# A change to a kernel

A Trainium2 kernel in raw Bass. Each change is traced through the code before it is run; then its result is given, and at the end why.

## The inputs

From the reference program:

~~~python
kernel_name = 'mk_early_fusion_d1_tok_img1024_r4_d589b7'
~~~

The reference program's inputs, by name, type and shape:

~~~text
x: float32 [32, 96, 96, 3]
txt: float32 [32, 128, 256]
L0_tok_W: float32 [256, 768]
L0_tok_b: float32 [256]
L0_attn_W_Q: float32 [256, 256]
L0_attn_W_K: float32 [256, 256]
L0_attn_W_V: float32 [256, 256]
L0_ffn_g_info: float32 [12, 2, 256]
L0_ffn_W_qkv: float32 [256, 768]
L0_ffn_W_proj: float32 [256, 256]
L0_ffn_b_proj: float32 [256]
~~~

## The kernel

This version passes the check below. Parts that the changes do not touch are left out, as marked.

~~~python
from contextlib import ExitStack
import concourse.bass as bass
from concourse import mybir
F32 = mybir.dt.float32
F16 = mybir.dt.float16
ALU = mybir.AluOpType
ACT = mybir.ActivationFunctionType
AX_X = mybir.AxisListType.X
B, D = 32, 256
NTOK, NTXT = 36, 128
T = NTOK + NTXT
PATCH = 768
H, DH, REG = 16, 16, 5
P = 128
TAIL = T - P
GAP = 64
PT = GAP + TAIL
NPAIR = B // 2
TQ = T + REG
QTAIL = TQ - P
KC = D // P
NE = B * NTOK // P
KE = PATCH // P
# ... lines 24 to 30 left out
C_ID, C_M0, C_MT, C_BB, C_OB = 0, 128, 256, 420, 548
C_REGBIG, C_NREG, C_REG, C_HALF = 612, 653, 694, 735
C_END = 737
def need(eng, sem, count):
    if not isinstance(count, int) or count > 0:
        eng.wait_ge(sem, count)
def upto(count, most):
    return min(count, most) if isinstance(count, int) else count
# ... lines 39 to 44 stand in the diff
                    emit(n, n % unroll, n // unroll)
            else:
                emit(t * unroll + (u - lag), (u - lag) % unroll, t + (u - lag) // unroll)
    for step in range(first, loop_from):
        one(step, None, 0)
    with eng.Fori(loop_from // unroll, loop_to // unroll) as t:
        for u in range(unroll):
            one(None, t, u)
    for step in range(loop_to, last):
        one(step, None, 0)
def fusion_program(nc, xt, txt, w_tok, b_tok, a_wqt, a_wkt, a_wv, f_wqkv, f_wqt, f_g, f_wp, f_bp, consts, consts16, out):
    scratch = {
        "h_tok": nc.dram_tensor("h_tok", (B * NTOK, D), F32).ap(),
        "q": nc.dram_tensor("q_split", (H, 2, DH, B, TQ), F16).ap(),
        "k": nc.dram_tensor("k_split", (H, 2, DH, B, T), F16).ap(),
        "sim": nc.dram_tensor("sim_parts", (2, H, B * T), F32).ap(),
        "cls": nc.dram_tensor("class_rows", (4, B * T), F16).ap(),
    }
    with ExitStack() as whole:
        def sb(name, shape, dt=F32, ctx=whole):
            return ctx.enter_context(nc.sbuf_tensor(name, shape, dt))
        con = sb("con", [P, C_END])
        ident16 = sb("ident16", [P, P], F16)
        h0 = sb("h0", [P, B, D])
        ht = sb("ht", [P, NPAIR, D])
        x2t = sb("x2t", [P, KC, B * T])
        wv2 = sb("wv2", [P, KC, D])
        wp = sb("wp", [P, KC, D])
        bp = sb("bp", [P, D])
        ident = con[:, C_ID:C_ID + P]
# ... lines 75 to 77 left out
def first_phase(nc, keep, scratch, xt, txt, w_tok, b_tok, a_wqt, a_wkt, a_wv, f_wqkv, f_wqt, f_g, f_wp, f_bp, consts):
    con, ident16, ident, h0, ht, x2t, wv2, wp, bp = keep
    with ExitStack() as ctx:
        def sb(name, shape, dt=F32):
            return ctx.enter_context(nc.sbuf_tensor(name, shape, dt))
        def sem(name):
            return ctx.enter_context(nc.semaphore(name))
        wt = sb("wt", [P, KE, D])
        bt = sb("bt", [P, D])
        wqt, wkt, wv = (sb(n, [P, KC, D]) for n in ("wqt", "wkt", "wv"))
        wqk = sb("wqk", [P, KC, D])
        wqk2 = sb("wqk2", [P, KC, 2 * D])
        wqt2 = sb("wqt2", [P, KC, D])
        gcol = sb("gcol", [P, KC])
        gsq = sb("gsq", [P, KC])
        gss = sb("gss", [P, KC])
        grn = sb("grn", [P, KC])
        gn = sb("gn", [P, KC])
        gblk = sb("gblk", [P, KC, H])
        wg = sb("wg", [P, KC, 32])
        mhalf = sb("mhalf", [P, 3])
        xi = [sb(f"xi{j}", [P, KE, P]) for j in range(3)]
        he = [sb(f"he{j}", [P, D]) for j in range(3)]
        st1, st2 = sb("st1", [P, 3, 6]), sb("st2", [P, 3, 6])
        mv1, mv2 = sb("mv1", [P, 3, 2]), sb("mv2", [P, 3, 2])
        ve1, ve2 = sb("ve1", [P, 3]), sb("ve2", [P, 3])
        rs1, rs2 = sb("rs1", [P, 3]), sb("rs2", [P, 3])
# ... lines 105 to 120 left out
            return ctx.enter_context(nc.psum_tensor(name, shape, F32))
        pT = ps("pT", [P, 2, 512])
        pP = ps("pP", [P, 2, 512])
# ... lines 124 to 130 stand in the diff
                 "wg_done wg_ready id16_ready st1_done mv1_done ve1_done rs1_done x1_ready t1_done x1t_ready qt_done qt_ready "
                 "v_done v_ready s_done sm_done nm_ready p_ready sum_added rsum_ready pt_done pts_ready pv_done h1_done "
                 "st2_done mv2_done ve2_done rs2_done x2_ready t2_done x2t_ready q_done q_hi q_lo q_dup k_done k_hi k_lo "
                 "sim_done sim_evac dve_turn pool_turn sp_turn").split()
        s = {n: sem(n) for n in names}
        st_he = [sem(f"st_he{j}") for j in range(3)]
# ... lines 137 to 172 stand in the diff
                        sp.dma_start(h0[NTOK:P, bass.ds(n * 2 + b, 1), :],
                                     txt[bass.ds(n * 2 + b, 1), 0:P - NTOK, :].rearrange("b t d -> t b d")).then_inc(ld_h[k], 16)
                        sp.dma_start(ht[GAP * b:GAP * b + TAIL, bass.ds(n, 1), :],
                                     txt[bass.ds(n * 2 + b, 1), P - NTOK:NTXT, :].rearrange("b t d -> t b d")).then_inc(ld_h[k], 16)
                def store_q(n, k, half):
                    sp.wait_ge(s["q_dup"], 2 * n + 2)
                    for i, src in enumerate((qh, ql)):
                        for c in range(KC):
                            dst = scratch["q"][c * 8:c * 8 + 8, i, :, :, :].rearrange("h d b t -> h d (b t)")
                            sp.dma_start(dst[:, :, bass.ds(n * 2 * TQ, 2 * TQ)],
                                         src[k][:, c, :, :].rearrange("p b t -> p (b t)")).then_inc(st_q[k], 16)
                def store_k(n, k, half):
                    sp.wait_ge(s["k_lo"], n + 1)
                    for i, src in enumerate((kh, kl)):
                        for c in range(KC):
                            dst = scratch["k"][c * 8:c * 8 + 8, i, :, :, :].rearrange("h d b t -> h d (b t)")
                            sp.dma_start(dst[:, :, bass.ds(n * 2 * T, 2 * T)], src[k][:, c, :]).then_inc(st_k[k], 16)
                def store_sim(n, k, half):
                    sp.wait_ge(s["sim_evac"], n + 1)
                    sp.sem_inc(s["sp_turn"], 1)
# ... lines 193 to 199 stand in the diff
                    sp.wait_ge(st_k[j], 64 * NPAIR // 2)
                    sp.wait_ge(st_s[j], 32 * NPAIR // 2)
            @block.gpsimd
            def _(pool):
                for i, (t, value) in enumerate(((ht[32:64, :, :], 0.0), (p2[:, P:P + PT], 0.0), (mx[96:P, :], 0.0),
                                                (mv1[96:P, :, :], 0.0), (mv2[96:P, :, :], 0.0), (su[:, :], 1.0),
# ... lines 206 to 214 stand in the diff
                        pool.sem_inc(s["pool_turn"], 1)
                        pool.tensor_scalar(ve[:, :], mv[:, :, 1], EPS, 1.0, ALU.add, ALU.mult).then_inc(s[f"ve{i}_done"], 1)
                        pool.wait_ge(s[f"ve{i}_done"], n + 1)
                        pool.tensor_tensor(rs[:, :], ve[:, :], mhalf[:, :], ALU.pow).then_inc(s[f"rs{i}_done"], 1)
                        pool.wait_ge(s[f"rs{i}_done"], n + 1)
                    return emit
                def register_copies(n, k, half):
                    pool.wait_ge(s["q_lo"], n + 1)
                    pool.sem_inc(s["pool_turn"], 1)
                    for i, t in enumerate((qh[k], ql[k])):
                        t3 = t[:, :, :, :].rearrange("p c b t -> p (c b) t")
# ... lines 226 to 260 stand in the diff
                            w = PT if j == 2 else P
                            mm = pe.transpose(pT[:, c, j * P:j * P + w], x[0:w, j, c * P:(c + 1) * P], ident[0:w, 0:w])
                    mm.then_inc(s[done], 1)
                def t1(n, k, half):
                    pe.wait_ge(s["x1_ready"], 3 * n + 3)
                    need(pe, s["x2t_ready"], (n - 2) * 2)
                    transpose_in(x1, "t1_done")
                def t2(n, k, half):
                    pe.wait_ge(s["x2_ready"], 3 * n + 3)
                    need(pe, s["x1t_ready"], upto((n + 3) * 2, 2 * NPAIR))
# ... lines 271 to 276 stand in the diff
                                           x1t[k][:, c, :, :].rearrange("p b t -> p (b t)"), start=(c == 0), stop=(c == KC - 1))
                    mm.then_inc(s["qt_done"], 1)
                def rows_by(lhs, rhs, done):
                    for b in range(2):
                        for c in range(KC):
                            pe.matmul(pV[:, 0, b * D:(b + 1) * D], lhs(b, c, 0, P), rhs(c), start=(c == 0), stop=(c == KC - 1))
                    for b in range(2):
                        w = GAP if b == 0 else TAIL
                        for c in range(KC):
                            mm = pe.matmul(pV[GAP * b:GAP * b + w, 1, 0:D], lhs(b, c, P, w), rhs(c), start=(c == 0), stop=(c == KC - 1))
# ... lines 287 to 292 stand in the diff
                def scores(n, k, half):
                    pe.wait_ge(s["qt_ready"], n + 1)
                    need(pe, s["sm_done"], 3 * n)
                    flat = x1t[k][:, :, :, :].rearrange("p c b t -> p c (b t)")
                    for b in range(2):
                        for c in range(KC):
                            pe.matmul(pS[:, b * P:(b + 1) * P], qt[:, c, b * T:b * T + P], flat[:, c, b * T:b * T + P],
                                      start=(c == 0), stop=(c == KC - 1))
                    for b in range(2):
                        w = GAP if b == 0 else TAIL
                        for c in range(KC):
                            mm = pe.matmul(pS[GAP * b:GAP * b + w, 2 * P:2 * P + T], qt[:, c, b * T + P:b * T + P + w],
                                           flat[:, c, b * T:b * T + T], start=(c == 0), stop=(c == KC - 1))
                    mm.then_inc(s["s_done"], 1)
# ... lines 307 to 312 stand in the diff
                    pe.transpose(pR[0:PT, 2 * P + PT:2 * P + 2 * PT], p2[0:PT, P:P + PT], ident[0:PT, 0:PT]).then_inc(s["pt_done"], 1)
                def context(n, k, half):
                    pe.wait_ge(s["pts_ready"], (n + 1) * 2)
                    need(pe, s["v_ready"], upto((n + 2) * 2, 2 * NPAIR))
                    for b in range(2):
                        pe.matmul(pV[:, 0, b * D:(b + 1) * D], pts[:, b * P:(b + 1) * P], v0[k][:, b, :], start=True, stop=True)
                    for b in range(2):
                        w = GAP if b == 0 else TAIL
                        pe.matmul(pV[GAP * b:GAP * b + w, 1, 0:D], pts[:, 2 * P + GAP * b:2 * P + GAP * b + w], v0[k][:, b, :],
                                  start=True, stop=False, skip_group_check=True)
                    pe.matmul(pV[0:PT, 1, 0:D], ptt[0:PT, :], vt[k][0:PT, :], start=False, stop=True,
                              skip_group_check=True).then_inc(s["pv_done"], 1)
                def qk_columns(n, col, done):
                    for m in range(KC):
                        for c in range(KC):
                            mm = pe.matmul(pP[:, m, 0:2 * T], wqk2[:, c, col + m * P:col + (m + 1) * P],
                                           x2t[:, c, bass.ds(n * 2 * T, 2 * T)], start=(c == 0), stop=(c == KC - 1))
# ... lines 330 to 335 stand in the diff
                    pe.wait_ge(s["q_lo"], n + 1)
                    qk_columns(n, D, "k_done")
                def simparts(n, k, half):
                    pe.wait_ge(s["q_hi"], 2 * n + 2)
                    need(pe, s["pts_ready"], upto((n + 2) * 2, 2 * NPAIR))
                    for c in range(KC):
                        pe.matmul(pR[32:64, 0:2 * T], con[:, C_OB + 32 * c:C_OB + 32 * c + 32], qsq[:, c, :],
                                  start=(c == 0), stop=(c == KC - 1), skip_group_check=True)
# ... lines 344 to 356 stand in the diff
                    for b in range(2):
                        nc.scalar.activation(p0[:, b, :], sm[:, b * P:(b + 1) * P], ACT.Exp, bias=nm[:, b:b + 1],
                                             accum_out=su[:, b:b + 1]).then_inc(s["p_ready"], 1)
# ... lines 360 to 365 left out
                def qt_copy(n, k, half):
                    act.wait_ge(s["qt_done"], n + 1)
                    need(act, s["s_done"], n)
                    nc.scalar.activation(qt[:, :, :], pP[:, :, 0:2 * T], ACT.Copy).then_inc(s["qt_ready"], 1)
                def v_copy(n, k, half):
                    act.wait_ge(s["v_done"], n + 1)
                    nc.scalar.activation(v0[k][:, :, :].rearrange("p b d -> p (b d)"), pV[:, 0, :], ACT.Copy).then_inc(s["v_ready"], 1)
                    nc.scalar.activation(vt[k][0:PT, :], pV[0:PT, 1, 0:D], ACT.Copy).then_inc(s["v_ready"], 1)
                def x1t_copy(n, k, half):
                    act.wait_ge(s["t1_done"], n + 1)
                    need(act, s["s_done"], n - 1)
                    nc.scalar.activation(x1t[k][:, :, :, 0:P], pT[:, :, 0:2 * P].rearrange("p c (b t) -> p c b t", b=2),
                                         ACT.Copy).then_inc(s["x1t_ready"], 1)
                    nc.scalar.activation(x1t[k][:, :, :, P:T],
                                         pT[:, :, 2 * P:3 * P].rearrange("p c (b t) -> p c b t", b=2)[:, :, :, 0:TAIL],
                                         ACT.Copy).then_inc(s["x1t_ready"], 1)
                def q_high(n, k, half):
                    act.wait_ge(s["q_done"], n + 1)
                    need(act, st_q[k], half * 64)
                    need(act, s["sim_done"], n)
                    q4 = pP[:, :, 0:2 * T].rearrange("p c (b t) -> p c b t", b=2)
                    nc.scalar.activation(qsq[:, :, :], pP[:, :, 0:2 * T], ACT.Square).then_inc(s["q_hi"], 1)
                    nc.scalar.activation(qh[k][:, :, :, 0:T], q4, ACT.Copy, scale=0.25).then_inc(s["q_hi"], 1)
                def k_high(n, k, half):
                    act.wait_ge(s["k_done"], n + 1)
                    need(act, st_k[k], half * 64)
                    nc.scalar.activation(kh[k][:, :, :], pP[:, :, 0:2 * T], ACT.Copy).then_inc(s["k_hi"], 1)
                def sim_copy(n, k, half):
# ... lines 394 to 423 stand in the diff
                def width(j):
                    return PT if j == 2 else P
# ... lines 426 to 433 left out
                def normalise(n, x, mv, rs, ready):
                    for j in range(3):
                        w = width(j)
                        dve.tensor_scalar(x[0:w, j, :], rows(n, j), mv[0:w, j, 0:1], rs[0:w, j:j + 1],
                                          ALU.subtract, ALU.mult).then_inc(s[ready], 1)
                def stats1(n, k, half):
                    dve.wait_ge(ld_h[k], half * 96 + 96)
                    stats(n, st1, mv1, 1)
                def norm1(n, k, half):
                    dve.wait_ge(s["rs1_done"], n + 1)
                    need(dve, s["t1_done"], n)
                    normalise(n, x1, mv1, rs1, "x1_ready")
                def masks(n, k, half):
                    dve.wait_ge(s["s_done"], n + 1)
                    need(dve, s["p_ready"], 5 * n)
# ... lines 449 to 454 left out
                    dve.tensor_scalar(nm[:, :], mx[:, :], -1.0, None, ALU.mult).then_inc(s["nm_ready"], 1)
                def sums(n, k, half):
# ... lines 457 to 460 left out
                def pts_copy(n, k, half):
                    dve.wait_ge(s["pt_done"], n + 1)
                    need(dve, s["pv_done"], n)
                    dve.tensor_copy(pts[:, :], pR[:, 0:2 * P + PT]).then_inc(s["pts_ready"], 1)
                    dve.tensor_copy(ptt[0:PT, :], pR[0:PT, 2 * P + PT:2 * P + 2 * PT]).then_inc(s["pts_ready"], 1)
                def h1_stats2(n, k, half):
                    dve.wait_ge(s["pv_done"], n + 1)
                    dve.wait_ge(s["rsum_ready"], n + 1)
                    for j in range(3):
                        r = width(j)
                        src = pV[:, 0, j * D:(j + 1) * D] if j < 2 else pV[0:PT, 1, 0:D]
                        dve.scalar_tensor_tensor(out=rows(n, j), in0=src, scalar=rsum[0:r, j:j + 1], in1=rows(n, j),
                                                 op0=ALU.mult, op1=ALU.add).then_inc(s["h1_done"], 1)
                    dve.wait_ge(s["h1_done"], 3 * n + 3)
                    stats(n, st2, mv2, 2)
                def norm2(n, k, half):
                    dve.wait_ge(s["rs2_done"], n + 1)
                    need(dve, s["t2_done"], n)
                    normalise(n, x2, mv2, rs2, "x2_ready")
                def x2t_copy(n, k, half):
# ... lines 481 to 485 left out
                def q_low(n, k, half):
                    dve.wait_ge(s["q_hi"], 2 * n + 2)
                    q4 = pP[:, :, 0:2 * T].rearrange("p c (b t) -> p c b t", b=2)
                    dve.scalar_tensor_tensor(out=ql[k][:, :, :, 0:T], in0=q4, scalar=0.25, in1=qh[k][:, :, :, 0:T],
                                             op0=ALU.mult, op1=ALU.subtract).then_inc(s["q_lo"], 1)
# ... lines 491 to 497 stand in the diff
    con, ident16, ident, h0, ht, x2t, wv2, wp, bp = keep
    with ExitStack() as ctx:
        def sb(name, shape, dt=F32):
            return ctx.enter_context(nc.sbuf_tensor(name, shape, dt))
        def sem(name):
            return ctx.enter_context(nc.semaphore(name))
        def ps(name, shape):
            return ctx.enter_context(nc.psum_tensor(name, shape, F32))
        QW = H * TQ + 32
        qs = [sb(f"qs{j}", [P, QW], F16) for j in range(4)]
        ks = [sb(f"ks{j}", [P, H, KPAD], F16) for j in range(4)]
# ... lines 509 to 512 left out
        em = sb("em", [P, H, TQ])
        et = sb("et", [P, H // 2, TQ])
        xc = [sb(f"xc{j}", [P, KC, 2 * T]) for j in range(2)]
        vm = [sb(f"vm{j}", [P, H, 32]) for j in range(4)]
        vt = [sb(f"vt2_{j}", [P, H, 32]) for j in range(4)]
        os_ = sb("os", [P, 4, TQ])
        rd = sb("rd", [P, 2, H])
# ... lines 520 to 541 left out
        s = {n: sem(n) for n in names}
        ld_set = sem("ld_set")
        ld_sim, nrm_ready, class_step, ext_t, ext_b, st_class = (sem(m) for m in (
            "ld_sim", "nrm_ready", "class_step", "ext_transposed", "range_spread", "st_class"))
        ld_stack = [sem(f"ld_stack{j}") for j in range(4)]
        ld_shift = [sem(f"ld_shift{j}") for j in range(4)]
        ld_xc = [sem(f"ld_xc{j}") for j in range(2)]
        st_out = [sem(f"st_out{j}") for j in range(2)]
# ... lines 550 to 555 left out
        DVE_SETUP = 2 * 5
        LOOP = (8, 32)
        NSTEP = 36
        def tiles(group):
# ... lines 560 to 569 left out
        with nc.Block() as block:
            @block.gpsimd
            def _(pool):
# ... lines 573 to 579 left out
                for i, (t, value) in enumerate(blank):
                    pool.memset(t, value).then_inc(s["set_up"], 1)
                    pool.wait_ge(s["set_up"], i + 1)
# ... lines 583 to 594 left out
            def _(sp):
                for i, dst in enumerate((sq, num)):
                    sp.dma_start(dst.rearrange("p (h t) -> p h t", h=H),
                                 scratch["sim"][i, :, :].rearrange("h (p t) -> p h t", t=QUARTER)).then_inc(ld_sim, 16)
                def load_features(n, k):
                    q3 = qs[k][:, 0:H * TQ].rearrange("p (h t) -> p h t", h=H)
                    for r in range(2):
                        sp.dma_start(q3[32 * r:32 * r + 32, :, :],
                                     scratch["q"][:, :, :, bass.ds(n, 1), :].rearrange("h k d b t -> (k d) h (b t)")).then_inc(ld_stack[k], 16)
                    sp.dma_start(ks[k][0:32, :, 0:T],
                                 scratch["k"][:, :, :, bass.ds(n, 1), :].rearrange("h k d b t -> (k d) h (b t)")).then_inc(ld_stack[k], 16)
                    for r, i in ((32, 1), (48, 0)):
                        sp.dma_start(ks[k][r:r + 16, :, 0:T],
                                     scratch["k"][:, i, :, bass.ds(n, 1), :].rearrange("h d b t -> d h (b t)")).then_inc(ld_stack[k], 16)
                def load_classes(n, k):
                    q3 = qs[k][:, 0:H * TQ].rearrange("p (h t) -> p h t", h=H)
                    for i, dst in enumerate((q3[64:66, :, 0:T], ks[k][64:66, :, 0:T])):
                        row = scratch["cls"][2 * i:2 * i + 2, bass.ds(n * T, T)].rearrange("r (a t) -> r a t", a=1)
                        sp.dma_start(dst, row.broadcast_to([2, H, T])).then_inc(ld_stack[k], 16)
                def load_stack(n, k, half):
                    need(sp, s["b_done"], NG * (n - 3))
                    load_features(n, k)
                    load_classes(n, k)
                def load_xc(n, k, half):
# ... lines 619 to 621 left out
                    need(sp, s["v_done"], 3 * (p - 1))
                    sp.dma_start(xc[k // 2][:, :, :], x2t[:, :, bass.ds(p * 2 * T, 2 * T)]).then_inc(ld_xc[k // 2], 16)
                def load_shift(n, k, half):
                    sp.wait_ge(s["mt_evac"], 2 * n + 2)
                    q3 = qs[k][:, 0:H * TQ].rearrange("p (h t) -> p h t", h=H)
                    q4 = qs[k][:, 0:H * TQ].rearrange("p (g e t) -> p g e t", e=2, t=TQ)
# ... lines 628 to 638 left out
                        sp.dma_start(out[bass.ds(p * 2 + b, 1), P:T, :].rearrange("b t d -> t (b d)"),
                                     ot[pp][GAP * b:GAP * b + TAIL, 2, :]).then_inc(st_out[pp], 16)
                for n in range(3):
# ... lines 642 to 656 stand in the diff
                for j in range(2):
                    sp.wait_ge(st_out[j], 48 * NPAIR // 2)
            @block.tensor
            def _(pe):
                pe.wait_ge(class_step, 8)
                pe.transpose(p_ext[0:2, 0:P], ext[:, :], ident).then_inc(ext_t, 1)
# ... lines 663 to 665 left out
                pe.wait_ge(s["set_up"], SETUP)
                pe.wait_ge(s["dve_set_up"], DVE_SETUP)
                def logits(pD, group, n, k, rows, shifted):
                    for h, at, slot in tiles(group):
# ... lines 670 to 677 left out
                        mm = pe.matmul(pD[at:at + m, slot * w:(slot + 1) * w], lhs, rhs, start=True, stop=True)
                    return mm
# ... lines 680 to 693 left out
                def pv_group(a):
                    def emit(n, k, half):
# ... lines 696 to 704 left out
                        for q in range(4):
                            h = 4 * a + q
                            dst = pO[32 * q:32 * q + 32, a // 2, (a % 2) * TQ:(a % 2 + 1) * TQ]
                            mm = pe.matmul(dst, vt[k][:, h, :], et[:, h // 2, :], start=False, stop=True, skip_group_check=True)
                        mm.then_inc(s["pv_done"], 1)
                    return emit
                def max_rows(n, k, half):
# ... lines 712 to 717 left out
                    pe.transpose(pM16[0:8, P:2 * P], mh[k % 2][:, 16:24], ident16[:, :]).then_inc(s["mt_done"], 1)
                def c1_first(n, k, half):
# ... lines 720 to 722 left out
                    else:
                        pe.wait_ge(s["v_ready"], upto(6 * (pair_of(n, half, k) + 2), 6 * NPAIR))
                    need(pe, s["of_copied"], n)
                    for a in range(4):
                        mm = pe.transpose(pX[:, 0, a * P:(a + 1) * P], os_[:, a, 0:P], ident)
                    mm.then_inc(s["c1_done"], 1)
                def c1_tail(n, k, half):
                    pe.wait_ge(s["mt_evac"], upto(2 * n + 6, 2 * B))
                    pe.sem_inc(s["pe_turn"], 1)
                    for a in range(4):
                        mm = pe.transpose(pX[0:QTAIL, 1, a * P:(a + 1) * P], os_[:, a, P:TQ], ident)
                    mm.then_inc(s["c1_done"], 1)
                def c2(n, k, half):
                    pe.wait_ge(s["on_ready"], 2 * n + 2)
                    for c in range(KC):
                        pe.transpose(pX[:, 0, c * TQ:c * TQ + P], on[:, 0, c * P:(c + 1) * P], ident)
                        mm = pe.transpose(pX[:, 0, c * TQ + P:(c + 1) * TQ], on[0:QTAIL, 1, c * P:(c + 1) * P], ident[0:QTAIL, 0:QTAIL])
                    mm.then_inc(s["c2_done"], 1)
                def rows_of(part, lhs, w_, done):
                    for b in range(2) if part == 0 else (part - 1,):
                        w, t, at = (GAP if b == 0 else TAIL, P, GAP * b) if part == 0 else (P, 0, 0)
                        dst = pX[at:at + w, 1, 0:D] if part == 0 else pX[:, 0, b * D:(b + 1) * D]
                        for c in range(KC):
                            mm = pe.matmul(dst, lhs(b, c, t, w), w_[:, c, :], start=(c == 0), stop=(c == KC - 1))
                    mm.then_inc(s[done], 1)
                def vproj(part):
# ... lines 749 to 774 left out
            def _(act):
                act.wait_ge(ld_sim, 32)
                nc.scalar.activation(nrm, sq, ACT.Sqrt).then_inc(nrm_ready, 1)
                act.wait_ge(s["set_up"], SETUP)
                act.wait_ge(class_step, CLASS_STEPS)
                def mt_copy(n, k, half):
# ... lines 781 to 783 left out
                    nc.scalar.activation(mr[k % 2][:, :], pM16[0:16, 0:P], ACT.Copy).then_inc(s["mt_evac"], 1)
                    nc.scalar.activation(mrt[k % 2][:, :], pM16[0:8, P:2 * P], ACT.Copy).then_inc(s["mt_evac"], 1)
                def os_copy(i):
                    def emit(n, k, half):
                        act.wait_ge(s["pv_done"], 4 * n + 2 * i + 2)
                        need(act, s["c1_done"], 2 * n)
                        nc.scalar.activation(os_[:, 2 * i:2 * i + 2, :].rearrange("p a t -> p (a t)"), pO[:, i, 0:2 * TQ],
                                             ACT.Copy).then_inc(s["os_ready"], 1)
                    return emit
                def of_copy(n, k, half):
                    act.wait_ge(s["c2_done"], n + 1)
                    nc.scalar.activation(of[k % 2][:, 0:KC * TQ], pX[:, 0, 0:KC * TQ], ACT.Copy).then_inc(s["of_copied"], 1)
                def v_tails(n, k, half):
# ... lines 797 to 799 left out
                    need(act, s["pv_done"], 4 * (n - 2))
                    for b in range(2):
                        src = pX[GAP * b:GAP * b + TAIL, 1, 0:D].rearrange("p (g e d) -> p g e d", e=2, d=DH)
                        dst = vt[k + b][:, :, 0:16].rearrange("p (g e) d -> p g e d", e=2)
                        for e in range(2):
                            nc.scalar.activation(dst[GAP * e:GAP * e + TAIL, :, e, :], src[:, :, e, :], ACT.Copy).then_inc(s["v_ready"], 1)
                def v_first(n, k, half):
# ... lines 807 to 809 left out
                    for b in range(2):
                        nc.scalar.activation(vm[k + b][:, :, 0:16], pX[:, 0, b * D:(b + 1) * D].rearrange("p (h d) -> p h d", h=H),
                                             ACT.Copy).then_inc(s["v_ready"], 1)
                def e_group(i):
                    tail, g = GROUPS[i]
                    def emit(n, k, half):
                        act.wait_ge(s["b_done"], NG * n + i + 1)
                        need(act, s["pv_done"], 4 * (n - 1) + i // 3 + 1)
                        dst = (et if tail else em)[:, 2 * g:2 * g + 2, :].rearrange("p a t -> p (a t)")
                        nc.scalar.activation(dst, pB[i % 2][:, 0:2 * TQ], ACT.Exp).then_inc(s["e_ready"], 1)
                    return emit
                between = {0: [(3, B, os_copy(1))], 1: [(1, B, mt_copy)], 7: [(3, B, of_copy), (2, B, os_copy(0))], 9: [(1, B, v_tails)],
                           11: [(1, B, v_first)]}
# ... lines 823 to 831 stand in the diff
                    chain[0] += 1
                    dve.wait_ge(class_step, chain[0])
                step(dve.memset(ones2[:, :], 1.0))
                dve.wait_ge(nrm_ready, 1)
                step(dve.reciprocal(rec, nrm))
                step(dve.scalar_tensor_tensor(out=cos, in0=num, scalar=1.0 / H, in1=rec, op0=ALU.mult, op1=ALU.mult))
                step(dve.tensor_reduce(sim[:, :], cos.rearrange("p (h t) -> p t h", h=H), AX_X, ALU.add))
                step(dve.tensor_scalar(nsim[:, :], sim[:, :], -1.0, None, ALU.mult))
                big = con[:, C_REGBIG:C_REGBIG + QUARTER]
                step(dve.tensor_tensor_reduce(junk[:, 0, :], nsim[:, :], big, 1.0, -3e38, ALU.subtract, ALU.max, ext[:, 0:1]))
                step(dve.tensor_tensor_reduce(junk[:, 1, :], sim[:, :], big, 1.0, -3e38, ALU.subtract, ALU.max, ext[:, 1:2]))
                step(dve.memset(cls[:, :, :], 0.0))
                dve.wait_ge(ext_t, 1)
                step(dve.tensor_reduce(g2[:, :], p_ext[0:2, 0:P], AX_X, ALU.max))
                step(dve.tensor_scalar(gd[:, :], ident[0:2, 0:2], g2[:, 0:1], None, ALU.mult))
                dve.wait_ge(ext_b, 1)
                step(dve.tensor_copy(rng[:, :], p_rng[:, 0:2]))
                step(dve.tensor_tensor(dd[:, 0:1], rng[:, 0:1], rng[:, 1:2], ALU.add))
                step(dve.tensor_scalar(dd[:, 1:2], dd[:, 0:1], 0.9, None, ALU.mult))
                step(dve.tensor_scalar(pos[:, :], sim[:, :], rng[:, 0:1], dd[:, 1:2], ALU.add, ALU.is_gt))
                nreg = con[:, C_NREG:C_NREG + QUARTER]
                reg = con[:, C_REG:C_REG + QUARTER]
                step(dve.tensor_tensor(ca[:, :], pos[:, :], nreg, ALU.mult))
                step(dve.scalar_tensor_tensor(out=cn[:, :], in0=ca[:, :], scalar=-1.0, in1=nreg, op0=ALU.mult, op1=ALU.add))
                step(dve.tensor_scalar(cls[:, 3, :], ca[:, :], -CLASS, None, ALU.mult))
                step(dve.tensor_tensor(ca[:, :], ca[:, :], reg, ALU.add))
# ... lines 858 to 863 stand in the diff
                        dve.wait_ge(s["a_done"], NG * n + i + 1)
                        c0 = 16 + 2 * g if tail else 2 * g
                        dve.tensor_reduce(mx[k % 2][:, c0:c0 + 2], pA[i % 2][:, 0:2 * T].rearrange("p (a t) -> p a t", t=T),
                                          AX_X, ALU.max).then_inc(s["a_max"], 1)
                    return emit
                def negate(n, k, half):
                    dve.wait_ge(s["a_max"], NG * n + NG)
                    need(dve, s["mt_done"], n - 1)
                    dve.tensor_scalar(mh[k % 2][:, :], mx[k % 2][:, :], -1.0, -CLASS, ALU.mult, ALU.max).then_inc(s["mh_ready"], 1)
# ... lines 873 to 879 left out
                def norm(i):
                    def emit(n, k, half):
                        r = QTAIL if i else P
                        dve.wait_ge(s["rd_ready"], 2 * n + 1 + i)
                        need(dve, s["c2_done"], n)
                        t4 = pX[0:r, i, :].rearrange("p (h e) -> p h e", e=32)
                        dve.scalar_tensor_tensor(out=on[0:r, i, :].rearrange("p (h d) -> p h d", h=H), in0=t4[:, :, 0:16],
                                                 scalar=con[0:r, C_HALF + i:C_HALF + i + 1],
                                                 in1=rd[0:r, i, :].rearrange("p (h a) -> p h a", a=1).broadcast_to([r, H, DH]),
                                                 op0=ALU.mult, op1=ALU.mult).then_inc(s["on_ready"], 1)
# ... lines 890 to 964 left out
~~~

## The check

Each version is built for the chip and then run in the instruction-level simulator with its race detector on. The run must end, and the outputs must be finite and agree with the reference within bounds. A version can fail by a data race, a semaphore race, a deadlock, NaN or inf, wrong values, a read of memory that it has not written, or a refusal by the build. The simulator fills memory that was never written with NaN and refuses most reads of bytes that still belong to an earlier tile.

## Change 1, to the kernel above

~~~diff
--- before.py
+++ after.py
@@ -39,6 +39,8 @@
 def run_steps(eng, stages, first, loop_from, loop_to, last, unroll):
     def one(step, t, u):
         for lag, total, emit in stages:
+            if t is not None and lag + total <= loop_from:
+                continue
             if t is None:
                 n = step - lag
                 if 0 <= n < total:
@@ -124,7 +126,7 @@
         pV = ps("pV", [P, 2, 512])
         pS = ps("pS", [P, 512])
         pR = ps("pR", [P, 512])
-        ld_w0, ld_w1, ld_w2 = sem("ld_w0"), sem("ld_w1"), sem("ld_w2")
+        ld_wt, ld_w0, ld_w1, ld_w2, ld_w3 = (sem(m) for m in ("ld_wt", "ld_w0", "ld_w1", "ld_w2", "ld_w3"))
         ld_xi = [sem(f"ld_xi{j}") for j in range(3)]
         ld_h = [sem(f"ld_h{j}") for j in range(2)]
         names = ("cleared e_done e_evac wqk_done wqk_ready gsq_ready gss_done gss_ready grn_ready gn_ready gblk_ready "
@@ -137,36 +139,44 @@
         st_q = [sem(f"st_q{j}") for j in range(2)]
         st_k = [sem(f"st_k{j}") for j in range(2)]
         st_s = [sem(f"st_s{j}") for j in range(2)]
+        EARLY = 3
         NS = 20
         LOOP = (6, 16)
         with nc.Block() as block:
             @block.sync
             def _(sp):
-                sp.dma_start(wt[:, :, :], w_tok).then_inc(ld_w0, 16)
+                def load_patches(n):
+                    sp.dma_start(xi[n % 3][:, :, :], xt[:, n, :, :]).then_inc(ld_xi[n % 3], 16)
+                sp.dma_start(wt[:, 0:KE // 2, :], w_tok[:, 0:KE // 2, :]).then_inc(ld_wt, 16)
+                load_patches(0)
+                sp.dma_start(wt[:, KE // 2:KE, :], w_tok[:, KE // 2:KE, :]).then_inc(ld_w0, 16)
+                load_patches(1)
                 sp.dma_start(bt[:, :], b_tok.broadcast_to([P, D])).then_inc(ld_w0, 16)
                 sp.dma_start(con[:, :], consts).then_inc(ld_w0, 16)
-                for j in range(3):
-                    sp.dma_start(xi[j][:, :, :], xt[:, j, :, :]).then_inc(ld_xi[j], 16)
+                load_patches(2)
                 for dst, src in ((wqt, a_wqt), (wkt, a_wkt), (wv, a_wv)):
                     sp.dma_start(dst[:, :, :], src).then_inc(ld_w1, 16)
-                sp.dma_start(wqk2[:, :, :], f_wqkv[:, :, 0:2 * D]).then_inc(ld_w2, 16)
-                sp.dma_start(wv2[:, :, :], f_wqkv[:, :, 2 * D:3 * D]).then_inc(ld_w2, 16)
+                sp.dma_start(gcol[:, :], f_g).then_inc(ld_w2, 16)
                 sp.dma_start(wqt2[:, :, :], f_wqt).then_inc(ld_w2, 16)
-                sp.dma_start(gcol[:, :], f_g).then_inc(ld_w2, 16)
-                sp.dma_start(wp[:, :, :], f_wp).then_inc(ld_w2, 16)
-                sp.dma_start(bp[:, :], f_bp.broadcast_to([P, D])).then_inc(ld_w2, 16)
-                for g in range(NE // 3):
-                    for j in range(3):
-                        n = 3 * g + j
-                        sp.wait_ge(s["e_evac"], n + 1)
-                        sp.dma_start(scratch["h_tok"][n * P:(n + 1) * P, :], he[j][:, :]).then_inc(st_he[j], 16)
-                        if n + 3 < NE:
-                            sp.dma_start(xi[j][:, :, :], xt[:, n + 3, :, :]).then_inc(ld_xi[j], 16)
-                for j in range(3):
-                    sp.wait_ge(st_he[j], 16 * NE // 3)
-                sp.wait_ge(s["cleared"], 1)
+                def embedded(n, k, half):
+                    sp.wait_ge(s["e_evac"], n + 1)
+                    sp.dma_start(scratch["h_tok"][n * P:(n + 1) * P, :], he[n % 3][:, :]).then_inc(st_he[n % 3], 16)
+                    if n + 3 < NE:
+                        load_patches(n + 3)
+                def late_weights(n, k, half):
+                    sp.dma_start(wqk2[:, :, :], f_wqkv[:, :, 0:2 * D]).then_inc(ld_w3, 16)
+                    sp.dma_start(wv2[:, :, :], f_wqkv[:, :, 2 * D:3 * D]).then_inc(ld_w3, 16)
+                    sp.dma_start(wp[:, :, :], f_wp).then_inc(ld_w3, 16)
+                    sp.dma_start(bp[:, :], f_bp.broadcast_to([P, D])).then_inc(ld_w3, 16)
+                for n in range(EARLY):
+                    embedded(n, 0, 0)
                 def load_h(n, k, half):
                     need(sp, s["st1_done"], (n - 1) * 3)
+                    if isinstance(n, int) and n == 0:
+                        sp.wait_ge(s["cleared"], 1)
+                    tiles = -(-(n + 1) * 2 * NTOK // P) if isinstance(n, int) and n < 7 else NE
+                    for j in range(3):
+                        need(sp, st_he[j], 16 * ((tiles + 2 - j) // 3))
                     for b in range(2):
                         tok = scratch["h_tok"][bass.ds(n * 2 * NTOK + b * NTOK, NTOK), :]
                         sp.dma_start(h0[0:NTOK, bass.ds(n * 2 + b, 1), :], tok).then_inc(ld_h[k], 16)
@@ -193,7 +203,8 @@
                     for i in range(2):
                         sp.dma_start(scratch["sim"][i, :, bass.ds(n * 2 * T, 2 * T)],
                                      ss[k][32 * (1 - i):32 * (1 - i) + H, :]).then_inc(st_s[k], 16)
-                run_steps(sp, [(-1, NPAIR, load_h), (4, NPAIR, store_q), (4, NPAIR, store_k), (4, NPAIR, store_sim)],
+                run_steps(sp, [(-1, NPAIR, load_h), (-EARLY, NE, lambda n, k, half: embedded(n, k, half) if n >= EARLY else None),
+                               (0, 1, late_weights), (4, NPAIR, store_q), (4, NPAIR, store_k), (4, NPAIR, store_sim)],
                           -1, 6, 14, NS, 2)
                 for j in range(2):
                     sp.wait_ge(st_q[j], 64 * NPAIR // 2)
@@ -206,9 +217,10 @@
                                                 (mhalf[:, :], -0.5), (wg[:, :, :], 0.0))):
                     pool.memset(t, value).then_inc(s["cleared"], 1)
                     pool.wait_ge(s["cleared"], i + 1)
-                pool.wait_ge(s["gss_ready"], 1)
-                pool.tensor_tensor(grn[:, :], gss[:, :], mhalf[:, 0:KC], ALU.pow).then_inc(s["grn_ready"], 1)
-                pool.wait_ge(s["grn_ready"], 1)
+                def weights(n, k, half):
+                    pool.wait_ge(s["gss_ready"], 1)
+                    pool.tensor_tensor(grn[:, :], gss[:, :], mhalf[:, 0:KC], ALU.pow).then_inc(s["grn_ready"], 1)
+                    pool.wait_ge(s["grn_ready"], 1)
                 def rstd(mv, ve, rs, i):
                     def emit(n, k, half):
                         pool.wait_ge(s[f"mv{i}_done"], (n + 1) * 3)
@@ -226,35 +238,40 @@
                         pool.tensor_copy(t3[:, :, T:TQ], t3[:, :, 0:REG]).then_inc(s["q_dup"], 1)
                         pool.wait_ge(s["q_dup"], 2 * n + i + 1)
                         pool.sem_inc(s["pool_turn"], 1)
-                run_steps(pool, [(4, NPAIR, register_copies), (0, NPAIR, rstd(mv1, ve1, rs1, 1)), (3, NPAIR, rstd(mv2, ve2, rs2, 2))],
+                run_steps(pool, [(1, 1, weights), (4, NPAIR, register_copies), (0, NPAIR, rstd(mv1, ve1, rs1, 1)), (3, NPAIR, rstd(mv2, ve2, rs2, 2))],
                           0, 6, 16, NS, 2)
             @block.tensor
             def _(pe):
-                pe.wait_ge(ld_w0, 48)
-                for n in range(NE):
+                def embed(n, k, half):
+                    step = n - EARLY
                     pe.wait_ge(ld_xi[n % 3], 16 * (n // 3 + 1))
-                    if n >= 2:
-                        pe.wait_ge(s["e_evac"], n - 1)
+                    need(pe, s["e_evac"], n - 1)
+                    if step >= 0:
+                        need(pe, s["qt_ready"], step - 2)
+                        need(pe, s["k_lo"], step - 4)
                     for c in range(KE):
+                        if n == 0 and c in (0, KE // 2):
+                            pe.wait_ge(ld_w0 if c else ld_wt, 48 if c else 16)
                         mm = pe.matmul(pP[:, n % 2, 0:D], xi[n % 3][:, c, :], wt[:, c, :], start=(c == 0), stop=(c == KE - 1))
                     mm.then_inc(s["e_done"], 1)
-                pe.wait_ge(ld_w1, 48)
-                for i in range(KC):
-                    for c in range(KC):
-                        mm = pe.matmul(pV[:, 0, i * D:(i + 1) * D], wqt[:, c, i * P:(i + 1) * P], wkt[:, c, :],
-                                       start=(c == 0), stop=(c == KC - 1))
-                mm.then_inc(s["wqk_done"], 1)
-                pe.wait_ge(s["gsq_ready"], 1)
-                pe.matmul(pR[:, 0:KC], con[:, C_BB:C_BB + P], gsq[:, :], start=True, stop=True).then_inc(s["gss_done"], 1)
-                pe.wait_ge(s["gblk_ready"], KC)
-                for i in range(KC):
-                    for c in range(KC):
-                        mm = pe.matmul(pS[:, i * H:(i + 1) * H], wqt2[:, c, i * P:(i + 1) * P], gblk[:, c, :],
-                                       start=(c == 0), stop=(c == KC - 1))
-                mm.then_inc(s["wg_done"], 1)
-                pe.wait_ge(s["wqk_ready"], 1)
-                pe.wait_ge(s["wg_ready"], 1)
-                pe.wait_ge(s["e_evac"], NE)
+                def weights(n, k, half):
+                    pe.wait_ge(ld_w1, 48)
+                    for i in range(KC):
+                        for c in range(KC):
+                            mm = pe.matmul(pV[:, 0, i * D:(i + 1) * D], wqt[:, c, i * P:(i + 1) * P], wkt[:, c, :],
+                                           start=(c == 0), stop=(c == KC - 1))
+                    mm.then_inc(s["wqk_done"], 1)
+                    pe.wait_ge(s["gsq_ready"], 1)
+                    pe.matmul(pR[:, 0:KC], con[:, C_BB:C_BB + P], gsq[:, :], start=True, stop=True).then_inc(s["gss_done"], 1)
+                def weights_g(n, k, half):
+                    pe.wait_ge(s["gblk_ready"], KC)
+                    for i in range(KC):
+                        for c in range(KC):
+                            mm = pe.matmul(pR[:, i * H:(i + 1) * H], wqt2[:, c, i * P:(i + 1) * P], gblk[:, c, :],
+                                           start=(c == 0), stop=(c == KC - 1))
+                    mm.then_inc(s["wg_done"], 1)
+                for n in range(EARLY):
+                    embed(n, 0, 0)
                 def transpose_in(x, done):
                     for c in range(KC):
                         for j in range(3):
@@ -271,6 +288,8 @@
                     transpose_in(x2, "t2_done")
                 def qproj(n, k, half):
                     need(pe, s["k_lo"], n - 2)
+                    if isinstance(n, int) and n + 2 + EARLY < NE:
+                        pe.wait_ge(s["e_evac"], n + 3 + EARLY)
                     for m in range(KC):
                         for c in range(KC):
                             mm = pe.matmul(pP[:, m, 0:2 * T], wqk[:, c, m * P:(m + 1) * P],
@@ -287,6 +306,8 @@
                     mm.then_inc(s[done], 1)
                 def vproj(n, k, half):
                     pe.wait_ge(s["x1t_ready"], (n + 1) * 2)
+                    if isinstance(n, int) and n == 0:
+                        pe.wait_ge(s["wqk_ready"], 1)
                     need(pe, s["h1_done"], (n - 1) * 3)
                     flat = x1t[k][:, :, :, :].rearrange("p c b t -> p c (b t)")
                     rows_by(lambda b, c, t, w: flat[:, c, b * T + t:b * T + t + w], lambda c: wv[:, c, :], "v_done")
@@ -307,6 +328,8 @@
                 def ptrans(n, k, half):
                     pe.wait_ge(s["p_ready"], 5 * n + 5)
                     need(pe, s["sim_evac"], n - 1)
+                    if isinstance(n, int) and n == 0:
+                        pe.wait_ge(s["wg_ready"], 1)
                     for b in range(2):
                         pe.transpose(pR[:, b * P:(b + 1) * P], p0[:, b, :], ident)
                     pe.transpose(pR[:, 2 * P:2 * P + PT], p2[0:PT, 0:P], ident[0:PT, 0:PT])
@@ -330,6 +353,8 @@
                     mm.then_inc(s[done], 1)
                 def qcols(n, k, half):
                     pe.wait_ge(s["x2t_ready"], (n + 1) * 2)
+                    if isinstance(n, int) and n == 0:
+                        pe.wait_ge(ld_w3, 64)
                     need(pe, s["qt_ready"], upto(n + 3, NPAIR))
                     qk_columns(n, 0, "q_done")
                 def kcols(n, k, half):
@@ -344,13 +369,15 @@
                         mm = pe.matmul(pR[0:32, 0:2 * T], wg[:, c, :], x2t[:, c, bass.ds(n * 2 * T, 2 * T)],
                                        start=(c == 0), stop=(c == KC - 1), skip_group_check=True)
                     mm.then_inc(s["sim_done"], 1)
-                run_steps(pe, [(2, NPAIR, vproj), (4, NPAIR, t2), (2, NPAIR, qproj), (1, NPAIR, t1), (3, NPAIR, ptrans),
+                run_steps(pe, [(-EARLY, NE, lambda n, k, half: embed(n, k, half) if n >= EARLY else None), (1, 1, weights), (2, 1, weights_g),
+                               (2, NPAIR, vproj), (4, NPAIR, t2), (2, NPAIR, qproj), (1, NPAIR, t1), (3, NPAIR, ptrans),
                                (4, NPAIR, qcols), (2, NPAIR, scores), (3, NPAIR, context), (4, NPAIR, kcols),
                                (4, NPAIR, simparts)], 0, *LOOP, NS, 2)
             @block.scalar
             def _(act):
-                act.wait_ge(s["wqk_done"], 1)
-                nc.scalar.activation(wqk[:, :, :].rearrange("p c d -> p (c d)"), pV[:, 0, :], ACT.Copy, scale=1.0 / 16.0).then_inc(s["wqk_ready"], 1)
+                def wqk_copy(n, k, half):
+                    act.wait_ge(s["wqk_done"], 1)
+                    nc.scalar.activation(wqk[:, :, :].rearrange("p c d -> p (c d)"), pV[:, 0, :], ACT.Copy, scale=1.0 / 16.0).then_inc(s["wqk_ready"], 1)
                 def exps(n, k, half):
                     act.wait_ge(s["nm_ready"], n + 1)
                     need(act, s["pt_done"], n)
@@ -394,30 +421,33 @@
                     act.wait_ge(s["sim_done"], n + 1)
                     need(act, st_s[k], half * 32)
                     nc.scalar.activation(ss[k][:, :], pR[0:64, 0:2 * T], ACT.Copy).then_inc(s["sim_evac"], 1)
-                run_steps(act, [(3, NPAIR, exps), (2, NPAIR, v_copy), (2, NPAIR, qt_copy), (1, NPAIR, x1t_copy), (4, NPAIR, q_high),
+                run_steps(act, [(1, 1, wqk_copy), (3, NPAIR, exps), (2, NPAIR, v_copy), (2, NPAIR, qt_copy), (1, NPAIR, x1t_copy), (4, NPAIR, q_high),
                                 (4, NPAIR, k_high), (4, NPAIR, sim_copy)], 0, *LOOP, NS, 2)
             @block.vector
             def _(dve):
                 dve.wait_ge(ld_w0, 48)
-                dve.tensor_copy(ident16[:, :], ident).then_inc(s["id16_ready"], 1)
-                for n in range(NE):
+                def embed_bias(n, k, half):
                     dve.wait_ge(s["e_done"], n + 1)
-                    if n >= 3:
-                        dve.wait_ge(st_he[n % 3], 16 * (n // 3))
+                    need(dve, st_he[n % 3], 16 * (n // 3))
                     dve.tensor_tensor(he[n % 3][:, :], pP[:, n % 2, 0:D], bt[:, :], ALU.add).then_inc(s["e_evac"], 1)
-                dve.wait_ge(ld_w2, 96)
-                dve.tensor_tensor(gsq[:, :], gcol[:, :], gcol[:, :], ALU.mult).then_inc(s["gsq_ready"], 1)
-                dve.wait_ge(s["gss_done"], 1)
-                dve.tensor_copy(gss[:, :], pR[:, 0:KC]).then_inc(s["gss_ready"], 1)
-                dve.wait_ge(s["grn_ready"], 1)
-                dve.tensor_tensor(gn[:, :], gcol[:, :], grn[:, :], ALU.mult).then_inc(s["gn_ready"], 1)
-                dve.wait_ge(s["gn_ready"], 1)
-                for c in range(KC):
-                    dve.tensor_scalar(gblk[:, c, :], con[:, C_OB + 32 * c:C_OB + 32 * c + H], gn[:, c:c + 1], None,
-                                      ALU.mult).then_inc(s["gblk_ready"], 1)
-                dve.wait_ge(s["wg_done"], 1)
-                dve.wait_ge(s["cleared"], 8)
-                dve.tensor_copy(wg[:, :, 0:H], pS[:, 0:KC * H].rearrange("p (c h) -> p c h", c=KC)).then_inc(s["wg_ready"], 1)
+                def weights(n, k, half):
+                    dve.tensor_copy(ident16[:, :], ident).then_inc(s["id16_ready"], 1)
+                    dve.wait_ge(ld_w2, 32)
+                    dve.tensor_tensor(gsq[:, :], gcol[:, :], gcol[:, :], ALU.mult).then_inc(s["gsq_ready"], 1)
+                    dve.wait_ge(s["gss_done"], 1)
+                    dve.tensor_copy(gss[:, :], pR[:, 0:KC]).then_inc(s["gss_ready"], 1)
+                def weights_g(n, k, half):
+                    dve.wait_ge(s["grn_ready"], 1)
+                    dve.tensor_tensor(gn[:, :], gcol[:, :], grn[:, :], ALU.mult).then_inc(s["gn_ready"], 1)
+                    dve.wait_ge(s["gn_ready"], 1)
+                    for c in range(KC):
+                        dve.tensor_scalar(gblk[:, c, :], con[:, C_OB + 32 * c:C_OB + 32 * c + H], gn[:, c:c + 1], None,
+                                          ALU.mult).then_inc(s["gblk_ready"], 1)
+                    dve.wait_ge(s["wg_done"], 1)
+                    dve.wait_ge(s["cleared"], 8)
+                    dve.tensor_copy(wg[:, :, 0:H], pR[:, 0:KC * H].rearrange("p (c h) -> p c h", c=KC)).then_inc(s["wg_ready"], 1)
+                for n in range(EARLY):
+                    embed_bias(n, 0, 0)
                 def rows(n, j):
                     return h0[:, bass.ds(n * 2 + j, 1), :].rearrange("p a d -> p (a d)") if j < 2 else \
                         ht[0:PT, bass.ds(n, 1), :].rearrange("p a d -> p (a d)")
@@ -491,7 +521,8 @@
                 def k_low(n, k, half):
                     dve.wait_ge(s["k_hi"], n + 1)
                     dve.tensor_tensor(kl[k][:, :, :], pP[:, :, 0:2 * T], kh[k][:, :, :], ALU.subtract).then_inc(s["k_lo"], 1)
-                run_steps(dve, [(3, NPAIR, masks), (1, NPAIR, norm1), (4, NPAIR, x2t_copy), (3, NPAIR, sums), (3, NPAIR, pts_copy),
+                run_steps(dve, [(-EARLY, NE, lambda n, k, half: embed_bias(n, k, half) if n >= EARLY else None), (1, 1, weights), (2, 1, weights_g),
+                                (3, NPAIR, masks), (1, NPAIR, norm1), (4, NPAIR, x2t_copy), (3, NPAIR, sums), (3, NPAIR, pts_copy),
                                 (4, NPAIR, q_low), (0, NPAIR, stats1), (3, NPAIR, h1_stats2), (4, NPAIR, k_low), (3, NPAIR, norm2)],
                           0, 6, 16, NS, 2)
 def second_phase(nc, keep, scratch, consts16, out):
@@ -642,15 +673,20 @@
                     load_features(n, n)
                 load_xc(0, 0, 0)
                 sp.wait_ge(s["set_up"], SETUP)
-                sp.wait_ge(s["dve_set_up"], DVE_SETUP)
-                for j in range(4):
+                sp.wait_ge(s["dve_set_up"], DVE_SETUP // 2)
+                def second_registers(j):
                     q3 = qs[j][:, 0:H * TQ].rearrange("p (h t) -> p h t", h=H)
                     sp.dma_start(q3[65:66, :, T:TQ], consts16[0:1, 0:H * REG].rearrange("o (h t) -> o h t", h=H)).then_inc(ld_set, 16)
+                for j in (0, 1, 3):
+                    second_registers(j)
                 sp.wait_ge(class_step, CLASS_STEPS)
                 sp.dma_start(scratch["cls"].rearrange("r (p t) -> p r t", t=QUARTER), cls[:, :, :]).then_inc(st_class, 16)
                 sp.wait_ge(st_class, 16)
-                for n in range(3):
-                    load_classes(n, n)
+                load_classes(0, 0)
+                load_classes(1, 1)
+                sp.wait_ge(s["dve_set_up"], DVE_SETUP)
+                load_classes(2, 2)
+                second_registers(2)
                 start = lambda first, emit: lambda n, k, half: None if isinstance(n, int) and n < first else emit(n, k, half)
                 run_steps(sp, [(-1, B, start(3, load_stack)), (0, B, start(2, load_xc)), (1, B, load_shift), (3, B, store_out)],
                           0, 4, 28, NSTEP, 4)
@@ -823,9 +859,10 @@
                 run_steps(act, [stage for i in range(NG) for stage in [(2, B, e_group(i))] + between.get(i, [])], 0, *LOOP, NSTEP, 4)
             @block.vector
             def _(dve):
-                for j in (0, 2):
+                def set_up(j):
                     for t, value in blank_stack(j):
                         dve.memset(t, value).then_inc(s["dve_set_up"], 1)
+                set_up(0)
                 chain = [0]
                 def step(ins):
                     ins.then_inc(class_step, 1)
@@ -858,6 +895,7 @@
                 dve.tensor_scalar(cls[:, 0, :], ca[:, :], CLASS, None, ALU.mult)
                 dve.tensor_scalar(cls[:, 1, :], cn[:, :], CLASS, None, ALU.mult)
                 dve.tensor_scalar(cls[:, 2, :], cn[:, :], -CLASS, None, ALU.mult).then_inc(class_step, 1)
+                set_up(2)
                 def a_max(i):
                     tail, g = GROUPS[i]
                     def emit(n, k, half):
~~~

### Trace

1. The diff, hunk by hunk.
 - `run_steps`: in the loop (`t is not None`), a stage with `lag + total <= loop_from` is skipped.
 - Semaphores: `ld_wt` and `ld_w3` are new; `EARLY = 3`.
 - SP: `wt` in two halves; patches interleaved; late weights on `ld_w3`; `embedded` becomes a stage with lag -3; `load_h` waits `st_he` and `cleared`.
 - Pool: `weights` becomes a stage (1, 1).
 - PE: `embed`, `weights`, `weights_g` become stages; `weights_g` writes pR instead of pS; new waits in `qproj`, `vproj`, `ptrans`, `qcols`.
 - Act: `wqk_copy` is a stage (1, 1).
 - DVE: `embed_bias`, `weights`, `weights_g` are stages; `wg` is read from pR.
 - Second phase: `set_up(2)` moves after the class chain; SP waits half of `DVE_SETUP` first.

2. Constants. NE = 32*36/128 = 9, KE = 6, NPAIR = 16, T = 164, TAIL = 36, PT = 100. Embed stage: lag -3, total 9, so n = step + 3 and steps run to 5. `lag + total` = 6 <= loop_from 6 gives skip. Weights: 2 or 3 <= 6, skip. `load_h` and the rest: lag + 16, kept. Prologue steps are 0..5 (SP -1..5), so n reaches 8. All nine tiles are covered. On SP at step -1, embed n = 2, which the lambda drops (n >= 3 needed). Good.

3. Could the epilogue repeat skipped stages? It uses t None with 0 <= n < total; step 16 + 3 = 19 is not below 9. No repeat.

4. SP order. Initially: wt half, xi0, wt half, xi1, bt, con, xi2, w1 x3, gcol, wqt2, then `embedded(0..2)`. Each waits e_evac n+1, stores he, loads xi[n+3]. The xi slot n%3 is free because e_evac n+1 follows e_done n+1. `ld_xi` counts: the second load into a slot is issued only after the first's consumption, so 16*(n//3+1) is unambiguous. `ld_w0` gets three increments, total 48, and every waiter asks 48. `ld_wt` 16. `ld_w1` 48, `ld_w2` 32, `ld_w3` 64 match.

5. load_h at step -1 (n = 0): tiles = ceil(72/128) = 1. Thresholds: j=0: 16*(3//3) = 16; j=1: 16*(2//3) = 0; j=2: 0. n=1: ceil(144/128) = 2: 16, 16, 0. n=2: 216, 2 tiles. n=3: 288, 3. n=4: 360, 3. n=5: 432, 4: j0 = 16*2 = 32. n=6: 504, 4. From n=7, NE: j0 = 16*(11//3) = 48, 48, 48. Is an intermediate threshold, 16 with the next store on the same semaphore, ambiguous? Could st_he[0] be incremented by tile 3's DMA before tile 0's is complete? `embedded(3)` on SP waits e_evac 4, and embed_bias(3) waits st_he[0] >= 16 first. So tile 0 is complete before tile 3's issue. Closed.

6. In what order does SP reach tiles against load_h? Step s: load_h(s+1), then embedded(s+3). Step 4: load_h(5) needs 4 tiles; embedded(3) was at step 0. Step 5: load_h(6), needs 4; embedded(8). Step 6 (loop): load_h(7) needs all, all issued by step 5. In the loop n is symbolic, so tiles = NE, thresholds 48. No self-wait. The last `st_he` increments complete without help.

7. load_h's `need(st1_done, (n-1)*3)` at step s: n=s+1, st1_done 3s means stats1 of s-1, which DVE does at step s-1. DVE at step s-1 begins with embed_bias(s+2), which needs e_done s+3: PE embed(s+2) at step s-1, needing xi(s+2) loaded by embedded(s-1), SP step s-4 or preamble. No cycle there. embed_bias(n) needs st_he of tile n-3, issued at SP step n-6, before. Fine.

8. PE embed against pP. Tile n uses bank n%2. Conflicts: qproj/qt_copy, qcols/k_low. embed at step s>=0 opens the step: waits qt_ready s-2 (n=s-3 done, step s-1's qproj) and k_lo s-4 (kcols n=s-5 done, step s-1). So all earlier pP users are evacuated. In step s afterwards, qproj(n=s-2) waits e_evac n+3+3 = s+4, tile s+3, the tile just embedded, while n+5 < 9, n <= 3, s <= 5. Correct; at s=5, e_evac 9. Before step 2 no user of pP but embed. Embed's own wait e_evac n-1 covers tile n-2. The values: s=3: qt_ready 1; s=4: qt_ready 2, k_lo 0; s=5: qt_ready 3, k_lo 1. Is qt_ready s-2 enough? By step s-1, qproj index s-3 means count s-2. Yes. qcols in the step follows qproj, whose wait holds.
 Deadlock question: qproj(3) at PE step 5 waits e_evac 9, DVE's step-5 first stage, which needs DVE through step 4. DVE step 4 includes k_low(0), needing PE kcols step 4. Before. Also st_he[2] >= 32 for tile 8: embedded(5) at SP step 2. Then SP steps 0..2 need load_h(3): st1_done 6, DVE step 1. Fine; st_q stores start at SP step 4, and SP reaches embedded(8) at step 5 only. embed(8) at PE step 5 needs xi 8 loaded by embedded(5), step 2. Fine.

9. PE step 1: embed(4), weights, t1(0). `weights` waits ld_w1, gsq_ready. DVE step 1: embed_bias(4), weights (gsq; then waits gss_done), norm1(0), stats1(1). PE weights: wqk into pV bank 0, then pR after gsq. DVE reads pR, sets gss_ready. Pool step 1: weights waits gss_ready, then pow; rstd(0) was at step 0. PE then t1(0) needs x1_ready from DVE norm1, after weights. No cycle.
 Act step 1: wqk_copy waits wqk_done, then x1t_copy. `gblk` waits follow at step 2: DVE weights_g needs grn_ready (Pool step 1), then gblk, then wg_done; PE step 2: embed(5), weights_g waits gblk. DVE step 2 began with embed_bias(5), needing e_done 6 from PE step 2's embed. Good.

10. pR sharing. PE weights_g overwrites pR cols 0:32; the prior reader is `gss` copy. PE waits gblk_ready, which descends from grn_ready, from gss_ready, from that copy. Closed. Next pR writer: ptrans(0) at step 3 waits wg_ready. Closed. pV: vproj(0) waits wqk_ready. qproj(0) also reads wqk, after vproj in stage order. x1t: on PE, vproj precedes. pS is no longer used by weights, and scores(0) is its first user.

11. pV bank and matmul `wqk` read of pV by act while PE writes pR: different banks. wg memset vs copy: `cleared` 8 waited at DVE; the memset list's printed entries are ht, p2, mx, mv1, mv2, su, mhalf, wg = 8. grn uses mhalf on Pool itself after memset with its own wait. wg read by simparts(0), step 4, after ptrans's wait on wg_ready in PE step 3. gn blocks reading con: DVE waited ld_w0 48 at start.

12. Removed waits. PE formerly waited ld_w0 48 at top; now embed(0) waits ld_wt at c=0 and ld_w0 48 at c=3. con/ident reads on PE later are covered. wqt2 and gcol: ld_w2 32 is waited on DVE only; PE reads wqt2 after gblk_ready, which is downstream. wqk2: qcols(0) waits ld_w3 64 at PE step 4. late_weights runs at SP step 0, ahead. kcols follows. wv2, wp, bp: used in the second phase; their loads are ordered by PE's wait, then the block's end. The prior code likewise had only a DVE wait in this phase, and the separate Blocks end with a join; the same shape is kept. SP's final waits on st_he: load_h from n=7 waits all 48, so the stores are complete on SP.

13. Cleared wait: formerly `cleared` 1 before load_h; now inside load_h for n=0. ht[32:64] memset is first, and cleared counts by pool in sequence, each waited. wait_ge 1 exact. Closed. ident16 copy precedes the second phase only; id16_ready has no printed first-phase waiter; block end orders it.

14. DVE he: embed_bias(n) writes he[n%3] after st_he 16*(n//3): n=3 gives 16. Stored. `k` in lambdas is unused. n is an int as only the prologue runs. `need` with negative counts skips. Pool `weights` waiting at step 1 stands before register_copies; harmless. DVE he reads bt: ld_w0. Act ACT.Copy of wqk at step 1 before exps: fine.

15. Second phase. DVE: set_up(0) 5 memsets, then class chain, then set_up(2). `blank_stack` is unprinted, 5 items each. dve_set_up reaches 5 after set_up(0); SP waits 5 then second_registers(0, 1, 3). Stacks 1 and 3 are Pool's (`set_up`, SETUP). The memsets on one engine complete in order, so 5 means stack 0's. Is `load_features(n, n)` for n=0..2 before the setup still disjoint from the blank regions? It was before the change; set_up(2) now later. Regions: qs rows 0..63 loaded, blanks presumably rows 64+; the registers columns T:TQ at row 65, and row-64 base memsets. The pairs of `load_features` and the blanks are unchanged and formerly unordered as well, so their disjointness does not depend on time.
 CLASS_STEPS wait: the last `class_step` increment is after three cls writes; the first two carry none. Unchanged.
 load_classes(2,2) and second_registers(2) come after dve_set_up 10. ld_set total is still 4*16.

16. Is anyone waiting ld_stack[2] or dve_set_up in a way that deadlocks? PE waits dve_set_up 10; DVE's set_up(2) needs the class chain, which needs ext_t and ext_b. PE does ext transposes, and `pe.wait_ge(s["set_up"])` follows them on printed lines; lines 663 to 665 are left out, but the ext_b producer sits naturally before the waits. DVE's chain then finishes. SP's class wait needs DVE and PE, and Act's `nrm_ready`, which waits for the `ld_sim` loads that SP has already issued. No cycle. ld_stack[2]: 4+2 DMAs counted as before, only their issue order among slots changed; each slot's wait is for its full total.

17. t2's `need(x1t_ready, upto((n+3)*2))` at PE step 4: 6, i.e. x1t(2), Act step 3. Act order is unaffected by wqk_copy. qcols(0) at step 4 needs qt_ready 3: qproj(2), step 4 earlier; Act's qt_copy(2) at Act step 4 comes after exps(1): nm_ready from DVE masks(1) at step 4 after embed_bias(7), which needs e_done 8, PE step 4's first. Good. qproj(2) waits e_evac 8, that same embed_bias(7): DVE step 4's first stage, needing DVE step 3 complete: norm2(0), rs2 from Pool step 3, h1_stats2(0), pv_done from PE step 3. All earlier.

18. Forecast. No fault survives. The riskiest new access is the embedding into pP beside projections, closed by `need(pe, s["qt_ready"], step - 2)`, `k_lo` step - 4 and qproj's `e_evac` wait. A pass is expected, with a small remainder for the left-out setup lines.

Verdict before the run: it passes the check (chance of passing: 82 in 100).

### Result

The version failed with a data race.

~~~text
RaceCondition: Single-core race (core 0)
WRITE(mv1) without proper synchronization with prior op WRITE(mv1) which is Pool instruction #8, but this WRITE is only synchronized with Pool instructions through #5.
Prior Instruction I-580 :  PL Memset wait:S[cleared]>=3 out=[dt.float32@mv1_set+576:[[6, 32], [1, 6]]] mode=Const constant=0  update:S[cleared]++1
Current Instruction I-1790 : DVE BNStatsAggregate out=[dt.float32@mv1_set:[[6, 128], [1, 2]]] in=[dt.float32@st1_set:[[18, 128], [1, 6]]]  update:S[mv1_done]++1
~~~

## Trying a fix

The message pairs two writes of `mv1`: Pool's fourth memset, #8, which waits for `cleared` >= 3 and raises it to 4, and DVE's aggregate in `stats1`, ordered only behind Pool #5. Counting back from #8, #5 is the `ht` memset, the one that SP's `cleared` 1 and then `ld_h` cover. Before the change DVE passed `dve.wait_ge(s["cleared"], 8)` in straight-line code, ahead of every stage. The change moved that wait into `weights_g` with lag 2, while `stats1` has lag 0 and writes `mv1` at steps 0 and 1. The repair must order DVE behind at least count 4 before step 0. Moving the wait to DVE's head restores the old order for `mv1`, and keeps `mx`, `mv2` and `wg` covered.

~~~diff
--- before.py
+++ after.py
@@ -427,4 +427,5 @@
             def _(dve):
                 dve.wait_ge(ld_w0, 48)
+                dve.wait_ge(s["cleared"], 8)
                 def embed_bias(n, k, half):
                     dve.wait_ge(s["e_done"], n + 1)
@@ -445,5 +446,4 @@
                                           ALU.mult).then_inc(s["gblk_ready"], 1)
                     dve.wait_ge(s["wg_done"], 1)
-                    dve.wait_ge(s["cleared"], 8)
                     dve.tensor_copy(wg[:, :, 0:H], pR[:, 0:KC * H].rearrange("p (c h) -> p c h", c=KC)).then_inc(s["wg_ready"], 1)
                 for n in range(EARLY):
~~~

All eight memsets now precede every DVE write of this phase, so `stats1(0)` and `stats1(1)` cannot meet the clearing of `mv1`. Pool reaches count 8 without waiting for another engine, so the earlier wait closes no cycle, and no count or space changes. The remaining risk is a second fault hidden by the first, chiefly in the delayed `set_up(2)`, whose regions rest on left-out lines, or in the embedding's use of `pP`. Both look ordered, so a pass is likely. Chance of passing: 88 in 100.

The patched version passed the check.

The run bears out that the first aggregate of `stats1` lacked an order behind the clearing of `mv1`; the patched version was not run on a chip. The patch cures the fault and keeps the staged setup. It gives up a possible overlap: the first three `embed_bias` calls now also wait for all eight memsets, though they touch none of those buffers. The order need not stand before step 0, as the try says: a wait inside `stats1` at `n == 0`, ahead of its aggregates, would also do, for 8, or for 4 with the wait in `weights_g` kept.

## Why change 1 failed

Two writes to the same memory from two engines need an order between them: the message asks for it, and the Trainium skill's overview page calls unsynced concurrent access a real hazard. Before the change, the straight-line wait ahead of `run_steps` protected these lines. On a chip nothing prevents the memset from landing last and zeroing real statistics; the memsets start early, so that is unlikely in practice (not run).

The trace in hindsight. Step 13 stopped short, which makes step 18's "No fault survives" false. Step 13 checked `cleared` for `load_h` and step 11 for `wg`, quoting "`cleared` 8 waited at DVE", and closed. Neither asked what else that wait had protected. Step 12 was headed "Removed waits" but took up only DMA semaphores, not the `cleared` wait that had moved two steps later.

The printed lines pointed to it: the memset list, the old wait's place, the two lags and the call `stats(n, st1, mv1, 1)`. The body of `stats` is left out; the message shows its write. Only `stats1(0)` lacked the order: at step 1 `norm1(0)` comes before `stats1(1)` and waits for `rs1_done`, which Pool raises after all its memsets. `mv2` is written by DVE at step 3, after the moved wait; `mx` likely is too, though its write stands in left-out lines of `masks`.

Steps 15 and 16 also leaned on unprinted lines ("presumably", "sits naturally"). The patched version leaves that code as it is, and it passed. Step 16 also miscounts: `load_features` issues five DMAs on `ld_stack[k]` and `load_classes` two, so "4+2 DMAs" should be 5+2; the change leaves that total as it was, so the slip did not matter here.

To carry over. When a wait in straight-line setup moves into a pipelined stage, list every buffer it had ordered and check that each stage that now runs before the wait and touches one of them is ordered in some other way.
